# A change to a kernel

A Trainium2 kernel in Tile. Each change is traced through the code before it is run; then its result is given, and at the end why.

## The inputs

The reference program's inputs, by name, type and shape:

~~~text
L0_attn_x: float32 [16, 512, 128]
L0_attn_qkv_w: float32 [128, 128]
L0_attn_temp: float32 [16, 1]
L0_attn_out_w: float32 [128, 128]
L0_attn_out_b: float32 [128]
L0_ffn_W1: float32 [4, 128, 512]
L0_ffn_b1: float32 [4, 512]
L0_ffn_W2: float32 [4, 512, 128]
L0_ffn_b2: float32 [4, 128]
L0_ffn_Wg: float32 [128, 4]
L0_ffn_bg: float32 [4]
L1_attn_w_qkv: float32 [128, 384]
L1_attn_w_proj: float32 [128, 128]
L1_attn_b_proj: float32 [128]
L1_ffn_expert_sel: float32 [32, 128]
L1_ffn_keys: float32 [32, 128, 64]
L1_ffn_values: float32 [32, 64, 128]
~~~

## The kernel

This version passes the check below.

~~~python
from contextlib import ExitStack
import concourse.bass as bass
import concourse.tile as tile
from concourse import mybir
from concourse._compat import with_exitstack
from concourse.masks import make_identity
F32 = mybir.dt.float32
F32R = mybir.dt.float32r
BF16 = mybir.dt.bfloat16
I32 = mybir.dt.int32
AF = mybir.ActivationFunctionType
ALU = mybir.AluOpType
AX = mybir.AxisListType
PSUM = bass.MemoryType.PSUM
DRAM = bass.MemoryType.DRAM
P = 128
NB = 16
T = 4
N = T * P
H = 16
HD = 8
E0, NC0 = 4, 4
E1, NC1 = 32, 16
UE = P // E1
TOPK = 4
LN_EPS = 1e-5
SCALE = HD**-0.5
HR = 3 * HD
KS = 4 * HR
KM = KS + 8
NKZ = 4
VS = 16
BLK = 256
BT = BLK // P
GROUPS = (((0, 4), (4, 10), (10, 16)), ((0, 4), (4, 10), (10, 16)))
XG = 9
GM = max(b - a for k in GROUPS for a, b in k)
MAXBLK = GM * N // BLK + E0 - 1
RING = 5
AHEAD = 1
GATES = 4
STATS = 6
FILL = 1
LEAD_IN = 11
LEAD = 24
BANKS_GELU = {"p1": 3, "p2": 2, "acc": 1, "mi": 2}
BANKS = {"p1": 3, "p2": 3, "acc": 1, "mi": 1}
SHARED = {"pr0": "hs", "pr1": "hh", "onl": "rb", "stage": "hh", "rope": "hl"}
@with_exitstack
def macaron(ctx: ExitStack, tc: tile.TileContext, a: dict, out: bass.AP):
    nc = tc.nc
    vec, act, gps, sync = nc.vector, nc.scalar, nc.gpsimd, nc.sync
    const = ctx.enter_context(tc.tile_pool(name="const", bufs=1))
    work = ctx.enter_context(tc.tile_pool(name="work", bufs=1))
    dram = ctx.enter_context(tc.tile_pool(name="dram", bufs=1, space=DRAM))
    pools = {"work": work, "const": const}
    banks = {}
    def share_psum(**bufs):
        if banks:
            pools["psum_stack"].close()
        stack = pools["psum_stack"] = ctx.enter_context(ExitStack())
        pools["ps"] = stack.enter_context(tc.tile_pool(name="ps", bufs=1, space=PSUM, reuse_waits="tile"))
        banks.update(bufs)
    share_psum(**BANKS_GELU)
    def psum(tag, shape=(P, N), dtype=F32):
        return pools["ps"].tile(list(shape), dtype, tag=tag, name=tag, bufs=banks[tag])
    def sb(tag, shape=(P, N), dtype=F32, bufs=1, pool="work"):
        return pools[pool].tile(list(shape), dtype, tag=SHARED.get(tag, tag), name=tag, bufs=bufs)
    def bc(ap, shape):
        return ap.to_broadcast(list(shape))
    def mm(out_, lhsT, rhs, start, stop):
        nc.tensor.matmul(out_, lhsT=lhsT, rhs=rhs, start=start, stop=stop)
    def mm3(out_, w, xs, start=True, stop=True):
        mm(out_, w[1], xs[0], start, False)
        mm(out_, w[0], xs[1], False, False)
        mm(out_, w[0], xs[0], False, stop)
    x = []
    def load_x(b):
        xb = const.tile([P, T, P], F32, tag=f"x{b}", name=f"x{b}")
        sync.dma_start(out=xb, in_=a["x"][b].rearrange("(p t) d -> p t d", t=T))
        x.append(xb)
    def held(name, shape, src, dtype=F32, pool="const"):
        t = sb(name, shape, dtype, pool=pool)
        sync.dma_start(out=t, in_=src)
        return t
    def split(name, cols, src, pool="const"):
        parts = [sb(name + p, (P, cols), F32R, pool=pool) for p in "hl"]
        for c in range(0, cols, N):
            w = min(N, cols - c)
            st = sb("stage", bufs=RING)[:, :w]
            sync.dma_start(out=st, in_=src[:, c : c + w])
            hi, lo = (p[:, c : c + w] for p in parts)
            act.copy(hi, st)
            vec.tensor_tensor(lo, st, hi, ALU.subtract)
        return parts
    def swap_pool(old, new, side):
        if old:
            stacks[old].close()
        stacks[new] = ctx.enter_context(ExitStack())
        pools[new] = stacks[new].enter_context(
            tc.tile_pool(name=new, bufs=1, side=side, reuse_waits="tile")
        )
    stacks = {}
    swap_pool(None, "lanes", "left")
    swap_pool(None, "early", "right")
    for b in range(*GROUPS[0][0]):
        load_x(b)
    ident = const.tile([P, P], F32, tag="ident", name="ident")
    make_identity(nc, ident)
    identb = const.tile([P, P], BF16, tag="identb", name="identb")
    vec.tensor_copy(identb, ident)
    identr = const.tile([P, P], F32R, tag="identr", name="identr")
    vec.tensor_copy(identr, ident)
    mhalf = const.tile([P, T], F32, tag="mhalf", name="mhalf")
    gps.memset(mhalf, -0.5)
    wg = held("wg", (P, E0), a["wg"])
    bg = held("bg", (P, E0), a["bg"])
    rank = held("rank", (P, E0), a["rank"])
    below = held("below", (P, P), a["below"], BF16)
    ones = held("ones", (P, P), a["ones"], BF16)
    onesf = held("onesf", (P, T * NB), a["onesf"])
    starts = held("starts", (P, MAXBLK), a["starts"])
    b1 = held("b1", (P, NC0, E0), a["b1"])
    b2 = held("b2", (P, E0), a["b2"])
    b2h = const.tile([P, E0], F32, tag="b2h", name="b2h")
    vec.tensor_scalar(b2h, b2, 0.5, None, ALU.mult)
    zero = sb("yrow", (P, BLK), bufs=2, pool="early")
    vec.memset(zero, 0.0)
    nblk = lambda k, g: (GROUPS[k][g][1] - GROUPS[k][g][0]) * N // BLK + E0 - 1
    rows_in, rows_out = [], []
    for g in range(max(len(k) for k in GROUPS)):
        n = max(nblk(k, g) for k in range(2) if g < len(GROUPS[k]))
        rows_in.append(dram.tile([n * BLK, P], F32, tag=f"rin{g}", name=f"rin{g}"))
        rows_out.append(dram.tile([n * BLK, P], F32, tag=f"rout{g}", name=f"rout{g}"))
    def clear(g, lo, hi):
        sync.dma_start(
            out=rows_in[g][lo * BLK : hi * BLK, :].rearrange("(p r) d -> p r d", p=P),
            in_=bc(zero.rearrange("p (r d) -> p r d", d=P)[:, :1, :], (P, (hi - lo) * BLK // P, P)),
        )
    w1s = dram.tile([E0, P, 2, NC0 * P], F32, tag="w1s", name="w1s")
    def stash(e):
        st = sb("stage", bufs=RING)
        sync.dma_start(out=st, in_=a["w1"][e])
        hi = sb("hs", dtype=F32R, bufs=RING)
        act.copy(hi, st)
        lo = sb("hl", dtype=F32R, bufs=RING)
        vec.tensor_tensor(lo, st, hi, ALU.subtract)
        yield
        for i, part in enumerate((hi, lo)):
            sync.dma_start(out=w1s[e, :, i, :], in_=part.bitcast(F32))
    def normed(bs, who, where, eng=None):
        most, *small = {"s": (STATS, F32, 2, "lanes"), "g": (GATES, F32, 2, "early")}.get(who, (1, F32, 2))
        n = len(bs)
        st = sb(who + "st", (P, most, T, 6), *small)
        mv = sb(who + "mv", (P, most, T, 2), *small)
        for i, b in enumerate(bs):
            for t in range(T):
                vec.bn_stats(st[:, i, t, :], x[b][:, t, :])
                vec.bn_aggr(mv[:, i, t, :], st[:, i, t, :])
        rs = sb(who + "rs", (P, most, T), *small)
        vec.tensor_scalar(rs[:, :n, :], mv[:, :n, :, 1], LN_EPS, None, ALU.add)
        gps.tensor_tensor(rs[:, :n, :], rs[:, :n, :], bc(mhalf[:, None, :], (P, n, T)), ALU.pow)
        yield
        xns = []
        for i, b in enumerate(bs):
            tag, bufs, pool = where(i)
            xn = sb(tag, (P, T, P), bufs=bufs, pool=pool)
            for t in range(T):
                (eng or vec).tensor_scalar(
                    xn[:, t, :], x[b][:, t, :], mv[:, i, t, 0:1], rs[:, i, t : t + 1], ALU.subtract, ALU.mult
                )
            xns.append(xn)
        return xns
    def turned(xn, ring="mi"):
        tp = psum(ring, xn.shape)
        for t in range(xn.shape[1]):
            nc.tensor.transpose(tp[:, t, :], xn[:, t, :], ident)
        return tp.rearrange("p t d -> p (t d)")
    def halves(tp, tags, bufs=1, pool="work"):
        xh = sb(tags[0], tp.shape, F32R, bufs, pool)
        act.copy(xh, tp)
        xl = sb(tags[1], tp.shape, F32R, bufs, pool)
        vec.tensor_tensor(xl, tp, xh, ALU.subtract)
        return xh, xl
    def add_back(b, yt, ring="mi"):
        tp = psum(ring, (P, T, P))
        for t in range(T):
            nc.tensor.transpose(tp[:, t, :], yt[:, t * P : (t + 1) * P], ident)
        vec.tensor_tensor(x[b], tp, x[b], ALU.add)
    def abreast(gens):
        gens = list(gens)
        while gens:
            gens = [g for g in gens if next(g, StopIteration) is not StopIteration]
            yield
    def staggered(gens):
        gens, live = list(gens), []
        while gens or live:
            live += gens[:1]
            del gens[:1]
            live = [g for g in live if next(g, StopIteration) is not StopIteration]
            yield
    groups = {}
    rows = {}
    def gates(k, g, bs):
        lo, hi = GROUPS[k][g]
        if bs[0] == lo:
            groups[k, g] = {"oh": sb("oh", (P, T * GM, E0), BF16, bufs=4, pool="early")}
        oh = groups[k, g]["oh"]
        xns = yield from normed(bs, "g", lambda i: ("xg", XG, "early"))
        yield
        yield from abreast(gate(k, b, xn, oh[:, (b - lo) * T : (b - lo + 1) * T, :]) for b, xn in zip(bs, xns))
    def gate(k, b, xn, oh):
        rows[k, b] = xn
        xf = sb("xf", bufs=GATES, pool="early")
        act.copy(xf, turned(xn))
        yield
        lp = psum("mi", (P, T, E0))
        for t in range(T):
            mm(lp[:, t, :], xf[:, t * P : (t + 1) * P], wg, True, True)
        lg = sb("lg0", (P, T, E0), bufs=GATES, pool="early")
        vec.tensor_tensor(lg, lp, bc(bg[:, None, :], (P, T, E0)), ALU.add)
        yield
        mx = sb("mx0", (P, T), bufs=GATES, pool="early")
        vec.tensor_reduce(mx, lg, AX.X, ALU.max)
        eq = sb("eq0", (P, T, E0), bufs=GATES, pool="early")
        vec.tensor_tensor(eq, lg, bc(mx[:, :, None], (P, T, E0)), ALU.is_equal)
        rk = sb("rk0", (P, T, E0), bufs=GATES, pool="early")
        vec.tensor_tensor(rk, eq, bc(rank[:, None, :], (P, T, E0)), ALU.mult)
        mr = sb("mr0", (P, T), bufs=GATES, pool="early")
        vec.tensor_reduce(mr, rk, AX.X, ALU.max)
        vec.tensor_tensor(oh, rk, bc(mr[:, :, None], (P, T, E0)), ALU.is_equal)
    def place(k, g):
        lo, hi = GROUPS[k][g]
        n = (hi - lo) * T
        nb = nblk(k, g)
        oh = groups[k, g]["oh"][:, :n, :]
        flat = oh.rearrange("p n e -> p (n e)")
        cp = psum("mi", (P, 2, n, E0))
        mm(cp[:, 0, :, :].rearrange("p n e -> p (n e)"), ones, flat, True, True)
        mm(cp[:, 1, :, :].rearrange("p n e -> p (n e)"), below, flat, True, True)
        cnt = sb("cnt", (P, T * GM, E0), pool="early")[:, :n, :]
        vec.tensor_copy(cnt, cp[:, 0, :, :])
        off = sb("off", (P, T * GM, E0), pool="early")[:, :n, :]
        vec.tensor_tensor(off, cp[:, 1, :, :], cnt, ALU.subtract)
        cum = sb("cum", (P, E0, T * GM), pool="early")[:, :, :n]
        for e in range(E0):
            vec.tensor_tensor_scan(cum[:, e, :], onesf[:, :n], cnt[:, :, e], 0.0, ALU.mult, ALU.add)
        vec.tensor_tensor(off, off, cum.rearrange("p e n -> p n e"), ALU.add)
        al = sb("al", (P, E0), I32, pool="early")
        vec.tensor_scalar(al, cum[:, :, n - 1], float(BLK - 1), None, ALU.add)
        sh = BLK.bit_length() - 1
        vec.tensor_scalar(al, al, sh, sh, ALU.logical_shift_right, ALU.logical_shift_left)
        alf = sb("alf", (P, E0), pool="early")
        vec.tensor_copy(alf, al)
        st = sb("st", (P, E0), pool="early")
        vec.tensor_tensor_scan(st, onesf[:, :E0], alf, 0.0, ALU.mult, ALU.add)
        vec.tensor_tensor(st, st, alf, ALU.subtract)
        vec.tensor_tensor(off, off, bc(st[:, None, :], (P, n, E0)), ALU.add)
        vec.tensor_tensor(off, off, oh, ALU.mult)
        posf = sb("posf", (P, T * GM), pool="early")[:, :n]
        vec.tensor_reduce(posf, off, AX.X, ALU.add)
        pos = sb("pos", (P, T * GM), I32, bufs=4, pool="early")
        groups[k, g]["placed"] = vec.tensor_copy(pos[:, :n], posf)
        groups[k, g]["pos"] = pos
        ge = sb("ge", (P, MAXBLK, E0), pool="early")[:, :nb, :]
        vec.tensor_tensor(
            ge, bc(starts[:, :nb, None], (P, nb, E0)), bc(st[:, None, :], (P, nb, E0)), ALU.is_ge
        )
        ids = sb("ids", (P, MAXBLK), bufs=2, pool="early")
        vec.tensor_reduce(ids[:, :nb], ge, AX.X, ALU.add)
        idi = sb("idi", (P, MAXBLK), I32, bufs=4, pool="early")
        vec.tensor_scalar(idi[:, :nb], ids[:, :nb], -1.0, None, ALU.add)
        groups[k, g]["ids"] = idi
        vec.tensor_tensor(ge[:, :, : E0 - 1], ge[:, :, : E0 - 1], ge[:, :, 1:], ALU.subtract)
        bp = sb("bp", (P, MAXBLK, NC0 + 1, E0), pool="early")[:, :nb, :, :]
        for c in range(NC0):
            vec.tensor_tensor(bp[:, :, c, :], ge, bc(b1[:, None, c, :], (P, nb, E0)), ALU.mult)
        vec.tensor_tensor(bp[:, :, NC0, :], ge, bc(b2h[:, None, :], (P, nb, E0)), ALU.mult)
        bias = sb("bias", (P, MAXBLK, NC0 + 1), bufs=4, pool="early")
        vec.tensor_reduce(bias[:, :nb, :], bp, AX.X, ALU.add)
        groups[k, g]["bias"] = bias
    def scatter(k, g):
        lo, hi = GROUPS[k][g]
        pos = groups[k, g]["pos"]
        key = f"scatter{k}{g}"
        for b in range(lo, hi):
            for t in range(T):
                i = (b - lo) * T + t
                ins = gps.indirect_dma_start(
                    out=rows_in[g][:, :],
                    out_offset=bass.IndirectOffsetOnAxis(ap=pos[:, i : i + 1], axis=0),
                    in_=rows[k, b][:, t, :],
                    in_offset=None,
                ).ins
                if i:
                    tc.declare_no_dep(ins, group=key, reason="no two tokens have the same position")
                tc.add_to_no_dep_group(key, ins)
                yield
    def load_block(k, g, j):
        e = nc.values_load(
            groups[k, g]["ids"][0:1, j : j + 1],
            engines=[mybir.EngineType.SP],
            min_val=0,
            max_val=E0 - 1,
            skip_runtime_bounds_check_because="it counts which of the E0 experts start by then, less one",
        )
        xb = sb("xb", (P, BT, P), bufs=AHEAD + 1, pool="early")
        groups[k, g]["load"] = sync.dma_start(
            out=xb, in_=rows_in[g][j * BLK : (j + 1) * BLK, :].rearrange("(p t) d -> p t d", t=BT)
        )
        w1 = sb("bw1", (P, 2, NC0 * P), F32R, bufs=AHEAD + 1, pool="early")
        sync.dma_start(out=w1.bitcast(F32), in_=w1s[bass.ds(e, 1)].rearrange("o p k n -> p (o k) n"))
        w2 = sb("bw2", (P, NC0 * P), bufs=AHEAD + 1, pool="early")
        sync.dma_start(out=w2, in_=a["w2"][bass.ds(e, 1)].rearrange("o p n -> p (o n)"))
        return halves(turned(xb, "p2"), ("bxh", "bxl"), AHEAD + 1, "early"), (w1[:, 0, :], w1[:, 1, :]), w2
    def block(k, g, j, xs, w1, w2):
        bias = groups[k, g]["bias"]
        acc = psum("acc", (P, BLK))
        for c in range(NC0):
            hp = psum("p1", (P, BLK))
            mm3(hp, [m[:, c * P : (c + 1) * P] for m in w1], xs)
            hs = sb("hs", (P, BLK), bufs=RING)
            act.activation(hs, hp, AF.Gelu, bias=bias[:, j, c : c + 1])
            mm(acc, w2[:, c * P : (c + 1) * P], hs, c == 0, c == NC0 - 1)
        yt = sb("ysT", (P, BT, P), bufs=2, pool="early")
        act.activation(
            yt.rearrange("p t d -> p (t d)"), acc, AF.Identity, bias=bias[:, j, NC0 : NC0 + 1], scale=0.5
        )
        yr = sb("yrow", (P, BT, P), bufs=2, pool="early")
        vec.tensor_copy(yr, turned(yt, "p2").rearrange("p (t d) -> p t d", t=BT))
        sync.dma_start(out=rows_out[g][j * BLK : (j + 1) * BLK, :].rearrange("(p t) d -> p t d", t=BT), in_=yr)
    def blocks(k, g, due=()):
        n = nblk(k, g)
        due = list(due)
        for j in range(n + AHEAD):
            if len(due) <= j < n:
                due.append(load_block(k, g, j))
            if j >= AHEAD:
                block(k, g, j - AHEAD, *due.pop(0))
    def gather(k, g, b):
        pos = groups[k, g]["pos"]
        for t in range(T):
            i = (b - GROUPS[k][g][0]) * T + t
            gps.indirect_dma_start(
                out=x[b][:, t, :],
                out_offset=None,
                in_=rows_out[g][: nblk(k, g) * BLK, :],
                in_offset=bass.IndirectOffsetOnAxis(ap=pos[:, i : i + 1], axis=0),
                compute_op=ALU.add,
            )
    def stats(bs):
        xns = yield from normed(bs, "s", lambda i: lane_ring(i, 0))
        yield
        yield from abreast(stat(*c) for c in zip(bs, xns, range(STATS)))
    def lane_ring(lane, i):
        if lane < 2:
            return f"s{i}", 2, "work"
        if lane < 4:
            return ("hh", "hl")[lane - 2], RING, "work"
        return f"f{lane}{i}", 1, "lanes"
    def stat(b, xn, lane):
        def buf(tag, shape=(P, N), dtype=F32):
            if tag in ("s0", "s1", "s2", "s3", "s4"):
                ring, bufs, pool = lane_ring(lane, int(tag[1]))
                return sb(ring, shape, dtype, bufs, pool)
            return sb(tag, shape, dtype, STATS, "lanes")
        tp = turned(xn)
        xh = buf("s1", dtype=F32R)
        act.copy(xh, tp)
        xl = buf("s2", dtype=F32R)
        vec.tensor_tensor(xl, tp, xh, ALU.subtract)
        xs = (xh, xl)
        yield
        wp = psum("mi")
        mm3(wp, wtok, xs)
        wsq = buf("s4")
        ss = buf("ss", (P, 1))
        act.activation(wsq, wp, AF.Square, accum_out=ss)
        w = buf("s3")
        vec.tensor_copy(w, wp)
        yield
        rn = buf("rn", (P, 1))
        vec.tensor_scalar(rn, ss, 1e-24, None, ALU.max)
        vec.reciprocal(rn, rn)
        hn = buf("hn", (P, H))
        vec.tensor_scalar(hn, headt, rn, None, ALU.mult)
        yield
        sp = psum("mi", (P, T, H))
        for t in range(T):
            mm(sp[:, t, :], wsq[:, t * P : (t + 1) * P], hn, True, True)
        mx = buf("mxs", (P, T))
        vec.tensor_reduce(mx, sp, AX.X, ALU.max)
        ex = buf("exs", (P, T, H))
        vec.tensor_tensor(ex, sp, bc(mx[:, :, None], (P, T, H)), ALU.subtract)
        act.activation(ex, ex, AF.Exp)
        yield
        den = buf("dens", (P, T))
        vec.tensor_reduce(den, ex, AX.X, ALU.add)
        rden = buf("rdens", (P, T))
        vec.reciprocal(rden, den)
        pi = buf("pi", (P, T, H))
        vec.tensor_tensor(pi, ex, bc(rden[:, :, None], (P, T, H)), ALU.mult)
        pix = buf("s0", (P, T * H, HD))
        vec.tensor_copy(pix, bc(pi.rearrange("p t h -> p (t h)")[:, :, None], (P, T * H, HD)))
        yield
        tp = turned(pix.rearrange("p (t h) d -> p t (h d)", t=T))
        pit = buf("s2")
        spi = buf("spi", (P, 1))
        act.activation(pit, tp, AF.Copy, accum_out=spi)
        prod = buf("s1")
        dr = buf("dr", (P, 1))
        vec.scalar_tensor_tensor(prod, pit, 1.0, wsq, ALU.mult, ALU.mult, accum_out=dr)
        rp = buf("rp", (P, 1))
        vec.tensor_scalar(rp, spi, 1e-8, None, ALU.add)
        vec.reciprocal(rp, rp)
        at = buf("at", (P, 1))
        vec.tensor_scalar(at, dr, rp, 1.0, ALU.mult, ALU.add)
        vec.reciprocal(at, at)
        ot = buf("s4")
        vec.scalar_tensor_tensor(ot, w, at, pit, ALU.mult, ALU.mult)
        yield
        yp = psum("mi")
        mm(yp, wout, ot, True, True)
        yt = buf("s1")
        act.activation(yt, yp, AF.Identity, bias=bout, scale=-1.0)
        yield
        add_back(b, yt)
    relu_in = {}
    def relu_prep(b):
        (xn,) = yield from normed((b,), "r", lambda i: ("s0", 2, "work"))
        yield
        tp = turned(xn)
        xs = halves(tp, ("s1", "s2"), 2)
        xf = sb("s4", bufs=2)
        act.copy(xf, tp)
        yield
        lp = psum("mi", (P, T, E1))
        for t in range(T):
            mm(lp[:, t, :], xf[:, t * P : (t + 1) * P], wsel, True, True)
        g = sb("g", (P, T, E1 + TOPK))
        vec.memset(g[:, :, E1:], -1.0)
        act.activation(g[:, :, :E1], lp, AF.Sigmoid)
        yield
        top = sb("top", (P, T, 8))
        rest = sb("rest", (P, T, E1 + TOPK))
        for t in range(T):
            vec.max(top[:, t, :], g[:, t, :E1])
        vec.memset(top[:, :, TOPK:], -1.0)
        yield
        for t in range(T):
            vec.match_replace(rest[:, t, :], top[:, t, :], g[:, t, :], 0.0)
        yield
        gf = sb("gf", (P, T, E1))
        vec.tensor_tensor(gf, g[:, :, :E1], rest[:, :, :E1], ALU.subtract)
        gs = sb("gs", (P, T, 3, E1), BF16)
        vec.tensor_copy(gs[:, :, 0, :], gf)
        vec.tensor_tensor(gf, gf, gs[:, :, 0, :], ALU.subtract)
        vec.tensor_copy(gs[:, :, 1, :], gf)
        vec.tensor_tensor(gs[:, :, 2, :], gf, gs[:, :, 1, :], ALU.subtract)
        yield
        tp = psum("mi", (3 * E1, N), BF16)
        for t in range(T):
            nc.tensor.transpose(tp[:, t * P : (t + 1) * P], gs[:, t, :, :].rearrange("p k e -> p (k e)"), identb)
        gt = sb("gt", (3 * E1, N), BF16)
        act.copy(gt, tp)
        yield
        gp = psum("mi")
        mm(gp, sel1, gt, True, True)
        gate_ = sb("s3", bufs=2)
        act.copy(gate_, gp)
        relu_in[b] = (xs, gate_)
    def relu(b, hurried):
        xs, gate_ = relu_in.pop(b)
        acc = psum("acc")
        for c in range(NC1):
            hp = psum("p1")
            mm3(hp, [w[:, c * P : (c + 1) * P] for w in keys], xs)
            hg = sb("hs", bufs=RING)
            vec.scalar_tensor_tensor(hg, hp, 0.0, gate_, ALU.max, ALU.mult)
            hh = sb("hh", dtype=F32R, bufs=RING)
            act.copy(hh, hg)
            hl = sb("hl", dtype=F32R, bufs=RING)
            (vec if hurried or c % 4 == 3 else gps).tensor_tensor(hl, hg, hh, ALU.subtract)
            mm3(acc, [w[:, c * P : (c + 1) * P] for w in vals], (hh, hl), c == 0, c == NC1 - 1)
            yield
        yt = sb("yt", bufs=2)
        act.activation(yt, acc, AF.Copy, scale=0.5)
        add_back(b, yt, "p2")
    def store(b):
        sync.dma_start(out=out[b].rearrange("(p t) d -> p t d", t=T), in_=x[b])
    pads = {}
    def make_pads():
        swap_pool("early", "late", "right")
        late = pools["late"]
        pat = late.tile([P, 4], F32, tag="pat", name="pat")
        sync.dma_start(out=pat, in_=a["pat"])
        for i in range(2):
            t = late.tile([P, T, H + 1, VS], F32, tag=f"v{i}", name=f"v{i}")
            gps.memset(t, 0.0)
            gps.memset(t[:, :, :, HD : HD + 1], 1.0)
            pads[f"v{i}"] = t
            yield
        for i in range(NKZ):
            for j in range(4):
                t = late.tile([KM, N], F32R, tag=f"kz{i}{j}", name=f"kz{i}{j}")
                gps.memset(t[:KS, :].bitcast(F32), 0.0)
                vec.tensor_copy(t[KS:KM, :], bc(pat[KS:KM, j : j + 1], (KM - KS, N)))
                pads[f"kz{i}{j}"] = t
                yield
    ready = {}
    def attn_prep(b):
        (xn,) = yield from normed((b,), "a", lambda i: ("s0", 2, "work"), eng=gps)
        yield
        xs = halves(turned(xn), ("s4", "s0"), 2)
        yield
        d = ready[b] = {}
        for n in ("q", "k"):
            t12 = []
            for part, tab in ((n, wts["cos"]), (n + "s", wts["sin"])):
                pp = psum("mi")
                mm3(pp, wts[part], xs)
                t = sb("rope", bufs=RING)
                vec.tensor_tensor(t, pp, tab, ALU.mult)
                t12.append(t)
                yield
            f = t12[0]
            gps.tensor_tensor(f, f, t12[1], ALU.add)
            h = sb("qkh", dtype=F32R, bufs=2, pool="late")
            act.copy(h, f)
            lo = sb("qkl", dtype=F32R, pool="late")
            gps.tensor_tensor(lo, f, h, ALU.subtract)
            dt = dram.tile([H, HR, N], F32, tag=f"{n}d", name=f"{n}d", bufs=2)
            for i, s in enumerate((h, h, lo) if n == "q" else (h, lo, h)):
                gps.dma_start(out=dt[:, i * HD : (i + 1) * HD, :], in_=s.bitcast(F32))
            d[n] = dt
            yield
        vp = pads[f"v{b % 2}"]
        wv = wts["v"]
        vps = psum("mi", (P, T, P))
        for t in range(T):
            tok = slice(t * P, (t + 1) * P)
            mm(vps[:, t, :], xs[1][:, tok], wv[0], True, False)
            mm(vps[:, t, :], xs[0][:, tok], wv[1], False, False)
            mm(vps[:, t, :], xs[0][:, tok], wv[0], False, True)
        for t in range(T):
            act.copy(vp[:, t, :H, :HD], vps[:, t, :].rearrange("p (h d) -> p h d", d=HD))
    units = {}
    def load_unit(u):
        b, g = divmod(u, 4)
        d = ready[b]
        qt = sb("qt", (KM, N), F32R, bufs=NKZ, pool="late")
        sync.dma_start(out=qt[:KS, :].bitcast(F32), in_=d["q"][4 * g : 4 * g + 4].rearrange("h r n -> (h r) n"))
        kz = []
        for j in range(4):
            t = pads[f"kz{u % NKZ}{j}"]
            sync.dma_start(out=t[HR * j : HR * (j + 1), :].bitcast(F32), in_=d["k"][4 * g + j])
            kz.append(t)
        units[u] = qt, kz
    def maxima(u):
        qt, kz = units[u]
        mneg = sb("mneg", (P, T, 4), bufs=3, pool="late")
        for t in range(T):
            for j in range(4):
                sp = psum("p1")
                mm(sp, qt[:KS, t * P : (t + 1) * P], kz[j][:KS, :], True, True)
                vec.tensor_reduce(mneg[:, t, j : j + 1], sp, AX.X, ALU.max, negate=True)
                if t < T - 1 or j < 3:
                    yield
        mh = sb("mh", (P, T, 4, 2), F32R, bufs=3, pool="late")
        vec.tensor_copy(mh[:, :, :, 0], mneg)
        vec.tensor_tensor(mh[:, :, :, 1], mneg, mh[:, :, :, 0], ALU.subtract)
        tp = psum("mi", (8, N), F32R)
        for t in range(T):
            nc.tensor.transpose(tp[:, t * P : (t + 1) * P], mh[:, t, :, :].rearrange("p j k -> p (j k)"), identr)
        act.copy(qt[KS:KM, :], tp)
        yield
    behind = []
    accs = {}
    def score(u, kt, j):
        qt, kz = units[u]
        sp = psum("p2")
        mm(sp, kz[j][:KM, kt * P : (kt + 1) * P], qt[:KM, :], True, True)
        pr = sb(f"pr{kt % 2}", bufs=RING)
        act.activation(pr, sp, AF.Exp, scale=SCALE)
        behind.append((u, kt, j, pr))
    def products(od):
        four = behind[:4]
        del behind[:4]
        u, kt = four[0][:2]
        b, g = divmod(u, 4)
        if kt == 0:
            accs[u] = psum("acc")
        acc = accs[u]
        with tc.manual_schedule(engines={mybir.EngineType.PE}):
            for *_, j, pr in reversed(four):
                vh = pads[f"v{b % 2}"][:, kt, 4 * g + j : 4 * g + j + 2, :].rearrange("p h d -> p (h d)")
                mm(acc[32 * j : 32 * j + 32, :], vh, pr, kt == 0, kt == T - 1)
        if kt == T - 1:
            os = sb("os", bufs=2, pool="late")
            act.copy(os, accs.pop(u))
            act.dma_start(out=od[b][g], in_=os)
    def attn_end(b, od):
        rows_ = od.rearrange("g (j r) n -> (g j) r n", r=32)
        ov = sb("ov", pool="late")
        gps.dma_start(out=ov, in_=rows_[:, :HD, :])
        den = sb("den", (P, N // HD), pool="late")
        gps.dma_start(out=den, in_=rows_[:, HD, :].rearrange("h (c w) -> h c w", c=HD))
        vec.reciprocal(den, den)
        rd = dram.tile([H, N], F32, tag="rd", name="rd", bufs=2)
        gps.dma_start(out=rd.rearrange("h (c w) -> h c w", c=HD), in_=den)
        rb = sb("rb", pool="late")
        gps.dma_start(out=rb, in_=bc(rd[:, None, :], (H, HD, N)))
        gps.tensor_tensor(ov, ov, rb, ALU.mult)
        oh = sb("onh", dtype=F32R, pool="late")
        act.copy(oh, ov)
        ol = sb("onl", dtype=F32R, pool="late")
        gps.tensor_tensor(ol, ov, oh, ALU.subtract)
        yield
        yp = psum("mi")
        mm3(yp, wts["proj"], (oh, ol))
        yt = sb("yt", bufs=2)
        act.activation(yt, yp, AF.Identity, bias=wts["bproj"])
        yield
        add_back(b, yt)
    def run(gen):
        for _ in gen:
            pass
    def abreast_of(group, most):
        lo, hi = group
        n = -(-(hi - lo) // most)
        cuts = [lo + (hi - lo) * i // n for i in range(n + 1)]
        return [range(p, q) for p, q in zip(cuts, cuts[1:])]
    def relus(hurried=0, after=None, beside=(), from_=0):
        beside = iter(beside)
        run(relu_prep(0))
        yield
        for b in range(NB):
            prep = relu_prep(b + 1) if b + 1 < NB else iter(())
            for _ in relu(b, b < hurried):
                next(prep, None)
                if b >= from_:
                    next(beside, None)
            run(prep)
            if after:
                after(b)
            yield
        run(beside)
    nk = [len(k) for k in GROUPS]
    run(abreast(gates(0, 0, (b,)) for b in range(*GROUPS[0][0])))
    place(0, 0)
    clear(0, 0, rows_in[0].shape[0] // BLK)
    run(scatter(0, 0))
    hold = ExitStack()
    hold.enter_context(tc.issue_after(groups[0, 0]["placed"].ins))
    stashed = [stash(e) for e in range(E0)]
    for gen in stashed:
        next(gen)
    for b in range(GROUPS[0][0][1], NB):
        load_x(b)
    run(abreast(stashed))
    due = [load_block(0, 0, 0)]
    with tc.issue_after(groups[0, 0]["load"].ins):
        for g in range(1, len(rows_in)):
            clear(g, 0, rows_in[g].shape[0] // BLK)
    wtok = split("wtok", P, a["wtok"])
    temp = held("temp", (P, H), a["temp"])
    heads = held("heads", (P, H), a["heads"])
    headt = const.tile([P, H], F32, tag="headt", name="headt")
    vec.tensor_tensor(headt, heads, temp, ALU.mult)
    wout = held("wout", (P, P), a["wout"])
    bout = held("bout", (P, 1), a["bout"])
    wsel = held("wsel", (P, E1), a["wsel"])
    sel1 = held("sel1", (3 * E1, P), a["sel1"], BF16)
    def gathered(k, g):
        for b in range(*GROUPS[k][g]):
            gather(k, g, b)
    carry = []
    for g in range(1, nk[0]):
        for bs in abreast_of(GROUPS[0][g], GATES):
            run(abreast([gates(0, g, bs)] + carry))
            carry = []
        place(0, g)
        carry = [scatter(0, g)]
    hold.close()
    for g in range(nk[0]):
        if g == nk[0] - 1:
            run(abreast(carry))
            carry = []
        blocks(0, g, due)
        due = ()
        last = None
        for bs in abreast_of(GROUPS[0][g], STATS):
            for b in bs:
                gather(0, g, b)
            run(abreast([stats(bs)] + carry + ([gates(1, g, last)] if last else [])))
            carry, last = [], bs
        for bs in abreast_of((last[0], last[-1] + 1), GATES):
            run(gates(1, g, bs))
        place(1, g)
        carry = [scatter(1, g)]
    run(abreast(carry))
    swap_pool("lanes", "weights", "left")
    keys = split("keys", NC1 * P, a["keys"], pool="weights")
    vals = split("vals", NC1 * P, a["vals"], pool="weights")
    nu, ns = 4 * NB, 64 * NB
    agenda = {}
    wts = {}
    ods = {}
    maxs = (s for u in range(nu) for s in maxima(u))
    taken = 0
    loaded = 0
    def spread(gen, steps):
        for s in steps:
            agenda.setdefault(s, []).append(gen)
    def load_to(n):
        nonlocal loaded
        while loaded < min(n, nu):
            load_unit(loaded)
            loaded += 1
    def take(n):
        nonlocal taken
        while taken < min(n, ns):
            next(maxs, None)
            taken += 1
    def lead_in():
        yield from make_pads()
        for n in ("q", "qs", "k", "ks", "v", "proj"):
            wts[n] = split("w" + n, P, a["w" + n], pool="late")
            yield
        for n, shape in (("bproj", (P, 1)), ("cos", (P, N)), ("sin", (P, N))):
            wts[n] = held(n, shape, a[n], pool="late")
        for b in range(1, NB):
            spread(attn_prep(b), [64 * b - 100 + 4 * i for i in range(9)] + [64 * b - 48])
        for _ in attn_prep(0):
            yield
            yield
        for s in sorted(k for k in agenda if k < 0):
            for gen in agenda[s]:
                next(gen, None)
            yield
        load_to(NKZ - 1)
        yield
        for n in range(0, LEAD, 2):
            take(n + 2)
            yield
    first = relus(FILL, beside=lead_in(), from_=LEAD_IN)
    for g in range(nk[1]):
        if g == nk[1] - 1:
            next(first)
        blocks(1, g)
        if g == nk[1] - 1:
            share_psum(**BANKS)
            for _ in range(FILL):
                next(first)
        gathered(1, g)
    run(first)
    for s in range(ns):
        u, n = divmod(s, 16)
        if s % 64 == 0:
            ods[s // 64] = dram.tile([4, P, N], F32, tag="od", name="od", bufs=2)
        score(u, *divmod(n, 4))
        for gen in agenda.get(s, ()):
            next(gen, None)
        if n == 2:
            load_to(u + NKZ)
        take(s + 1 + LEAD)
        if len(behind) > 7:
            products(ods)
            if (s - 7) % 64 == 60:
                spread(attn_end((s - 7) // 64, ods[(s - 7) // 64]), (s + 1, s + 25, s + 28))
        if s == ns - 48:
            second = relus(after=store)
            next(second)
    while behind:
        products(ods)
    end = attn_end(NB - 1, ods[NB - 1])
    next(end)
    for s in sorted(k for k in agenda if k >= ns):
        for gen in agenda[s]:
            next(gen, None)
    next(second)
    run(end)
    run(second)
def _constants():
    import ml_dtypes
    import numpy as np
    f = np.float32
    inv = f(1.0) / f(10000.0) ** (np.arange(0, HD, 2, dtype=f) / f(HD)) * f(3.0)
    ang = np.arange(N, dtype=f)[:, None] * inv[None, :]
    tabs = []
    for v, sign in ((np.cos(ang), 1.0), (np.sin(ang), -1.0)):
        v = v.astype(f).reshape(P, T, HD // 2, 1) * np.array([sign, 1.0], f)
        v = v.reshape(P, T, HD).transpose(2, 1, 0).reshape(HD, N)
        tabs.append(np.tile(v, (H, 1)))
    sel1 = np.zeros((3, E1, P), f)
    for e in range(E1):
        sel1[:, e, e * UE : (e + 1) * UE] = 1.0
    heads = np.zeros((P, H), f)
    heads[np.arange(P), np.arange(P) // HD] = 1.0
    pat = np.zeros((P, 4), f)
    for j in range(4):
        pat[KS + 2 * j : KS + 2 * j + 2, j] = 1.0
    return {
        "cos": tabs[0],
        "sin": tabs[1],
        "below": np.triu(np.ones((P, P), f), 1).astype(ml_dtypes.bfloat16),
        "ones": np.ones((P, P), ml_dtypes.bfloat16),
        "onesf": np.ones((P, T * NB), f),
        "starts": np.tile(np.arange(MAXBLK, dtype=f) * BLK, (P, 1)),
        "sel1": sel1.reshape(3 * E1, P).astype(ml_dtypes.bfloat16),
        "heads": heads,
        "pat": pat,
        "rank": np.tile(np.arange(E0, 0, -1, dtype=f), (P, 1)),
    }
def kernel(**inputs):
    import numpy as np
    import concourse.bacc as bacc
    from concourse.bass_utils import run_bass_kernel_spmd
    v = {k: np.asarray(t) for k, t in inputs.items()}
    wqkv = v["L1_attn_w_qkv"].reshape(P, 3, P)
    swapped = wqkv.reshape(P, 3, P // 2, 2)[:, :, :, ::-1].reshape(P, 3, P)
    laid = {
        "x": v["L0_attn_x"],
        "wtok": v["L0_attn_qkv_w"].T,
        "temp": np.broadcast_to(v["L0_attn_temp"].reshape(1, H), (P, H)),
        "wout": v["L0_attn_out_w"].T,
        "bout": v["L0_attn_out_b"].reshape(P, 1),
        "w1": v["L0_ffn_W1"],
        "b1": v["L0_ffn_b1"].reshape(E0, NC0, P).transpose(2, 1, 0),
        "w2": v["L0_ffn_W2"].reshape(E0, NC0, P, P).transpose(0, 2, 1, 3).reshape(E0, P, NC0 * P),
        "b2": v["L0_ffn_b2"].T,
        "wg": v["L0_ffn_Wg"],
        "bg": np.broadcast_to(v["L0_ffn_bg"].reshape(1, E0), (P, E0)),
        "wq": wqkv[:, 0],
        "wqs": swapped[:, 0],
        "wk": wqkv[:, 1],
        "wks": swapped[:, 1],
        "wv": wqkv[:, 2],
        "wproj": v["L1_attn_w_proj"],
        "bproj": v["L1_attn_b_proj"].reshape(P, 1),
        "wsel": v["L1_ffn_expert_sel"].T,
        "keys": v["L1_ffn_keys"].reshape(E1, P, NC1, UE).transpose(1, 2, 0, 3).reshape(P, NC1 * P),
        "vals": v["L1_ffn_values"].reshape(E1, NC1, UE, P).transpose(0, 2, 1, 3).reshape(P, NC1 * P),
        **_constants(),
    }
    nc = bacc.Bacc("TRN2", target_bir_lowering=False, num_devices=1)
    arrays, aps = {}, {}
    for name, t in laid.items():
        t = np.ascontiguousarray(t)
        arrays[f"in_{name}"] = t
        aps[name] = nc.dram_tensor(f"in_{name}", t.shape, mybir.dt.from_np(t.dtype), kind="ExternalInput").ap()
    out = nc.dram_tensor("out", (NB, N, P), F32, kind="ExternalOutput").ap()
    with tile.TileContext(nc, schedule_with_timeline_sim=True) as tc:
        macaron(tc, aps, out)
    r = run_bass_kernel_spmd(nc, [arrays], core_ids=[0])
    return r.results[0]["out"]
~~~

## The check

Each version is built for the chip and then run in the instruction-level simulator with its race detector on. The run must end, and the outputs must be finite and agree with the reference within bounds. A version can fail by a data race, a semaphore race, a deadlock, NaN or inf, wrong values, a read of memory that it has not written, or a refusal by the build. The simulator fills memory that was never written with NaN and refuses most reads of bytes that still belong to an earlier tile. Tile gives a tile its slot at its first write; tiles of one tag take their slots in the order in which the code first writes them, while other ready work may be reordered; a deadlock over slots is found when the kernel is built. The race detector takes semaphore waits and drains, with what follows from them, as order. Queue order serves between TensorE's matmuls and transposes, except in the row-tile case below; on another engine it does not order a compute instruction's write after an earlier compute instruction's read, whatever the distance. It also counts as data races, when nothing orders them, two engines on one PSUM bank and 32-partition quadrant, reads included; two matmuls from different row tiles of one tiling mode into one bank and quadrant; and two Pool instructions in which different Q7 cores both read or both write the same 16 partitions, the cores being counted from each operand's start partition. A wait on an engine's compute instruction covers its earlier compute instructions. Most reads of SBUF or PSUM bytes last written under another tensor's name are refused, padding included.

## Change 1, to the kernel above

~~~diff
--- before.py
+++ after.py
@@ -37,7 +37,9 @@
 GM = max(b - a for k in GROUPS for a, b in k)
 MAXBLK = GM * N // BLK + E0 - 1
 RING = 5
-AHEAD = 1
+AHEAD = 2
+CLEAR = 3
+PAIR = 1
 GATES = 4
 STATS = 6
 FILL = 1
@@ -137,21 +139,16 @@
             out=rows_in[g][lo * BLK : hi * BLK, :].rearrange("(p r) d -> p r d", p=P),
             in_=bc(zero.rearrange("p (r d) -> p r d", d=P)[:, :1, :], (P, (hi - lo) * BLK // P, P)),
         )
-    w1s = dram.tile([E0, P, 2, NC0 * P], F32, tag="w1s", name="w1s")
+    w1s = sb("w1s", (P, E0, 2, NC0 * P), F32R, pool="early")
     def stash(e):
         st = sb("stage", bufs=RING)
         sync.dma_start(out=st, in_=a["w1"][e])
-        hi = sb("hs", dtype=F32R, bufs=RING)
-        act.copy(hi, st)
-        lo = sb("hl", dtype=F32R, bufs=RING)
-        vec.tensor_tensor(lo, st, hi, ALU.subtract)
-        yield
-        for i, part in enumerate((hi, lo)):
-            sync.dma_start(out=w1s[e, :, i, :], in_=part.bitcast(F32))
+        act.copy(w1s[:, e, 0, :], st)
+        vec.tensor_tensor(w1s[:, e, 1, :], st, w1s[:, e, 0, :], ALU.subtract)
     def normed(bs, who, where, eng=None):
-        most, *small = {"s": (STATS, F32, 2, "lanes"), "g": (GATES, F32, 2, "early")}.get(who, (1, F32, 2))
+        most, *small = {"s": (PAIR, F32, 4, "lanes"), "g": (GATES, F32, 3, "early")}.get(who, (1, F32, 2))
         n = len(bs)
-        st = sb(who + "st", (P, most, T, 6), *small)
+        st = sb(who + "st", (P, most, T, 6), F32, 1, *small[2:])
         mv = sb(who + "mv", (P, most, T, 2), *small)
         for i, b in enumerate(bs):
             for t in range(T):
@@ -201,34 +198,37 @@
             yield
     groups = {}
     rows = {}
-    def gates(k, g, bs):
+    def gates(k, g, bs, ring=lambda i: ("xf", GATES, "early")):
         lo, hi = GROUPS[k][g]
         if bs[0] == lo:
             groups[k, g] = {"oh": sb("oh", (P, T * GM, E0), BF16, bufs=4, pool="early")}
         oh = groups[k, g]["oh"]
         xns = yield from normed(bs, "g", lambda i: ("xg", XG, "early"))
         yield
-        yield from abreast(gate(k, b, xn, oh[:, (b - lo) * T : (b - lo + 1) * T, :]) for b, xn in zip(bs, xns))
-    def gate(k, b, xn, oh):
+        yield from abreast(
+            gate(k, g, b, xns[i], oh[:, (b - lo) * T : (b - lo + 1) * T, :], ring(i)) for i, b in enumerate(bs)
+        )
+    def gate(k, g, b, xn, oh, ring):
         rows[k, b] = xn
-        xf = sb("xf", bufs=GATES, pool="early")
+        xf = sb(ring[0], bufs=ring[1], pool=ring[2])
         act.copy(xf, turned(xn))
         yield
         lp = psum("mi", (P, T, E0))
         for t in range(T):
             mm(lp[:, t, :], xf[:, t * P : (t + 1) * P], wg, True, True)
-        lg = sb("lg0", (P, T, E0), bufs=GATES, pool="early")
+        lg = sb("lg0", (P, T, E0), bufs=STATS, pool="early")
         vec.tensor_tensor(lg, lp, bc(bg[:, None, :], (P, T, E0)), ALU.add)
         yield
-        mx = sb("mx0", (P, T), bufs=GATES, pool="early")
+        mx = sb("mx0", (P, T), bufs=STATS, pool="early")
         vec.tensor_reduce(mx, lg, AX.X, ALU.max)
-        eq = sb("eq0", (P, T, E0), bufs=GATES, pool="early")
+        eq = sb("eq0", (P, T, E0), bufs=STATS, pool="early")
         vec.tensor_tensor(eq, lg, bc(mx[:, :, None], (P, T, E0)), ALU.is_equal)
-        rk = sb("rk0", (P, T, E0), bufs=GATES, pool="early")
+        rk = sb("rk0", (P, T, E0), bufs=STATS, pool="early")
         vec.tensor_tensor(rk, eq, bc(rank[:, None, :], (P, T, E0)), ALU.mult)
-        mr = sb("mr0", (P, T), bufs=GATES, pool="early")
+        mr = sb("mr0", (P, T), bufs=STATS, pool="early")
         vec.tensor_reduce(mr, rk, AX.X, ALU.max)
-        vec.tensor_tensor(oh, rk, bc(mr[:, :, None], (P, T, E0)), ALU.is_equal)
+        ins = vec.tensor_tensor(oh, rk, bc(mr[:, :, None], (P, T, E0)), ALU.is_equal)
+        groups[k, g].setdefault("chosen", []).append(ins)
     def place(k, g):
         lo, hi = GROUPS[k][g]
         n = (hi - lo) * T
@@ -309,7 +309,9 @@
             out=xb, in_=rows_in[g][j * BLK : (j + 1) * BLK, :].rearrange("(p t) d -> p t d", t=BT)
         )
         w1 = sb("bw1", (P, 2, NC0 * P), F32R, bufs=AHEAD + 1, pool="early")
-        sync.dma_start(out=w1.bitcast(F32), in_=w1s[bass.ds(e, 1)].rearrange("o p k n -> p (o k) n"))
+        sync.dma_start(
+            out=w1.bitcast(F32), in_=w1s.bitcast(F32)[:, bass.ds(e, 1), :, :].rearrange("p o k n -> p (o k) n")
+        )
         w2 = sb("bw2", (P, NC0 * P), bufs=AHEAD + 1, pool="early")
         sync.dma_start(out=w2, in_=a["w2"][bass.ds(e, 1)].rearrange("o p n -> p (o n)"))
         return halves(turned(xb, "p2"), ("bxh", "bxl"), AHEAD + 1, "early"), (w1[:, 0, :], w1[:, 1, :]), w2
@@ -329,14 +331,18 @@
         yr = sb("yrow", (P, BT, P), bufs=2, pool="early")
         vec.tensor_copy(yr, turned(yt, "p2").rearrange("p (t d) -> p t d", t=BT))
         sync.dma_start(out=rows_out[g][j * BLK : (j + 1) * BLK, :].rearrange("(p t) d -> p t d", t=BT), in_=yr)
-    def blocks(k, g, due=()):
+    def blocks(k, g, beside=()):
         n = nblk(k, g)
-        due = list(due)
+        due = []
+        beside = iter(beside)
         for j in range(n + AHEAD):
-            if len(due) <= j < n:
+            if j < n:
                 due.append(load_block(k, g, j))
+                with tc.issue_after(groups[k, g]["load"].ins):
+                    next(beside, None)
             if j >= AHEAD:
                 block(k, g, j - AHEAD, *due.pop(0))
+        run(beside)
     def gather(k, g, b):
         pos = groups[k, g]["pos"]
         for t in range(T):
@@ -348,10 +354,11 @@
                 in_offset=bass.IndirectOffsetOnAxis(ap=pos[:, i : i + 1], axis=0),
                 compute_op=ALU.add,
             )
-    def stats(bs):
-        xns = yield from normed(bs, "s", lambda i: lane_ring(i, 0))
-        yield
-        yield from abreast(stat(*c) for c in zip(bs, xns, range(STATS)))
+    def stats(g, bs, first):
+        xns = yield from normed(bs, "s", lambda i: lane_ring(first + i, 0))
+        yield
+        yield from abreast(stat(*c) for c in zip(bs, xns, range(first, STATS)))
+        yield from gates(1, g, bs, lambda i: lane_ring(first + i, 2))
     def lane_ring(lane, i):
         if lane < 2:
             return f"s{i}", 2, "work"
@@ -648,20 +655,20 @@
     nk = [len(k) for k in GROUPS]
     run(abreast(gates(0, 0, (b,)) for b in range(*GROUPS[0][0])))
     place(0, 0)
-    clear(0, 0, rows_in[0].shape[0] // BLK)
-    run(scatter(0, 0))
-    hold = ExitStack()
-    hold.enter_context(tc.issue_after(groups[0, 0]["placed"].ins))
-    stashed = [stash(e) for e in range(E0)]
-    for gen in stashed:
-        next(gen)
     for b in range(GROUPS[0][0][1], NB):
         load_x(b)
-    run(abreast(stashed))
-    due = [load_block(0, 0, 0)]
-    with tc.issue_after(groups[0, 0]["load"].ins):
-        for g in range(1, len(rows_in)):
-            clear(g, 0, rows_in[g].shape[0] // BLK)
+    clear(0, 0, rows_in[0].shape[0] // BLK)
+    ahead = [gates(0, 1, bs) for bs in abreast_of(GROUPS[0][1], GATES)]
+    for i, gen in enumerate(ahead):
+        with tc.issue_after(groups[0, 0]["chosen"][1].ins if i == 0 else groups[0, 0]["placed"].ins):
+            next(gen)
+    run(scatter(0, 0))
+    with tc.issue_after(groups[0, 0]["placed"].ins):
+        for e in range(E0):
+            stash(e)
+        for gen in ahead:
+            run(gen)
+    place(0, 1)
     wtok = split("wtok", P, a["wtok"])
     temp = held("temp", (P, H), a["temp"])
     heads = held("heads", (P, H), a["heads"])
@@ -674,28 +681,24 @@
     def gathered(k, g):
         for b in range(*GROUPS[k][g]):
             gather(k, g, b)
-    carry = []
-    for g in range(1, nk[0]):
-        for bs in abreast_of(GROUPS[0][g], GATES):
-            run(abreast([gates(0, g, bs)] + carry))
-            carry = []
-        place(0, g)
-        carry = [scatter(0, g)]
-    hold.close()
+    blocks(0, 0, beside=(clear(g, j, min(j + CLEAR, n)) for g in (1, 2) for n in (rows_in[g].shape[0] // BLK,) for j in range(0, n, CLEAR)))
+    run(scatter(0, 1))
+    for bs in abreast_of(GROUPS[0][2], GATES):
+        run(gates(0, 2, bs))
+    place(0, 2)
+    carry = [scatter(0, 2)]
     for g in range(nk[0]):
         if g == nk[0] - 1:
             run(abreast(carry))
             carry = []
-        blocks(0, g, due)
-        due = ()
-        last = None
+        if g:
+            blocks(0, g)
         for bs in abreast_of(GROUPS[0][g], STATS):
             for b in bs:
                 gather(0, g, b)
-            run(abreast([stats(bs)] + carry + ([gates(1, g, last)] if last else [])))
-            carry, last = [], bs
-        for bs in abreast_of((last[0], last[-1] + 1), GATES):
-            run(gates(1, g, bs))
+            run(abreast(carry))
+            carry = []
+            run(abreast(stats(g, bs[i : i + PAIR], i) for i in range(0, len(bs), PAIR)))
         place(1, g)
         carry = [scatter(1, g)]
     run(abreast(carry))
~~~

### Trace

1. Hunks in order.
- Constants: `AHEAD` 1→2, new `CLEAR = 3`, `PAIR = 1`.
- `w1s` moves from DRAM to SBUF pool "early", F32R, shape (128, 4, 2, 512); `stash` writes it directly.
- `normed`: "s" uses `PAIR` with 4 bufs, "g" has 3 bufs, `st` tiles have 1 buf.
- `gates`/`gate`: ring argument for `xf`; small tags go to `bufs=STATS`; records "chosen".
- `load_block`: `bw1` is loaded SBUF→SBUF from `w1s` at register index `e`.
- `blocks`: `beside` iterator under `issue_after`.
- `stats`: one batch per generator, followed by `gates(1, g, ...)` on `lane_ring(lane, 2)`.
- Driver: new order of clears, gates, `place`, `scatter`, `blocks`.

2. SBUF growth, bytes per partition. `w1s` is 4·2·512·4 = 16384. One more slot each: `xb` 1024, `bw1` 4096, `bw2` 2048, `bxh` and `bxl` 1024 each, 9216 in all. Small gate tags add under 1 KiB. Growth is about 25.5 KiB in "early".

Does the first phase fit?
- const: `x` 32768, idents and constants about 4.3 KiB with `wtok`, `wout`; roughly 37 KiB.
- work: `hs`, `hh`, `hl` 5×2 KiB each = 30; `s0`..`s4` 2×2 KiB each = 20; `yt` 4; `g`, `rest`, `gf`, `gs`, `gt` about 4; roughly 58 KiB.
- lanes: `f4i`, `f5i` 10×2 KiB = 20, small tags about 5; 25 KiB.
- early: `xg` 18, `xf` 8, `w1s` 16, `bw1` 12, `bw2` 6, `xb`/`bxh`/`bxl` 9, `yrow` 2, `ysT` 2, small about 6; 79 KiB.

That sums to about 199 KiB, under the roughly 208 KiB usable that the Trainium skill, "SBUF — State Buffer", gives for trn2.

3. Second phase. `swap_pool("lanes", "weights", "left")` runs before `blocks(1, g)`, while "early" stays open until `make_pads`. `keys` and `vals` are 2 parts × 2048 × 4 B each: 32768 B in total for both pairs? Recount: one part is 2048·4 = 8192 B, four parts give 32768. Sum 37 + 58 + 32 + 79 = 206 KiB. This is within 5 KiB of the limit, so bytes follow.

4. Bytes, without padding.
- const: x 32768; ident 512, identb 256, identr 512, mhalf 16, wg/bg/rank 48, below 256, ones 256, onesf 256, starts 60, b1 64, b2/b2h 32, wtok 1024, temp/heads/headt 192, wout 512, bout 4, wsel 128, sel1 256: 37152.
- work: 30720 + 20480 + yt 4096 + g 576 + rest 576 + top 128 + gf 512 + gs 768 + gt 1024 + r/a stats 2×(96+64+32) = 384: 59264.
- weights: 32768.
- early: xg 18432, xf 8192, w1s 16384, bw1 12288, bw2 6144, xb/bxh/bxl 9216, yrow 2048, ysT 2048, oh 768, gst 384, gmv 384, grs 192, gate tags 1344, cnt/off/cum 1152, posf/pos 480, ge 240, ids/idi 360, bp 1200, bias 1200, al/alf/st 48: 82504.

Total 211688 against about 212,800, leaving about 1,100 B. About 70 small slots padded to 32 B take perhaps 500 B more. It fits narrowly; the exact limit is only approximate, so a refusal for space stays possible. The same sum for the first phase: lanes 20480 + exs/pi 3072 + hn 384 + nine small tags of 6 slots near 1700 + stats near 400 = about 26000, below the 32768 of weights.

5. `w1s` writes and read. `act.copy(w1s[:, e, 0, :], st)` then the subtract into part 1, for e = 0..3, all traced before `blocks(0, 0)`. All 16384 B are written before the first `load_block`. The DMA has F32 on both sides, so no cast, and SP may issue it. Partition stays dim 0; `e` in 0..3 offsets by 4096 B within the row. Whether the builder accepts a register offset on an SBUF-side source: the Trainium skill does not say. Open as a build risk.

6. `xg` ring, 9 slots. Batches 0–3 take four slots, released by `scatter(0, 0)`. Batches 4–9 take six: five free slots, and batch 9 needs batch 0's slot, released by `scatter(0, 0)`, traced before `run(gen)` and dependent only on `place(0, 0)` and `clear(0, 0)`. `ahead[1]`'s first step only computes statistics. Batches 10–15 need slots of 1–3 and 4–6, freed by `scatter(0, 1)`, traced earlier. In the loop for g = 0, `carry` (`scatter(0, 2)`) now runs before `stats`; batches 0–3 of k = 1 reuse slots of 7–9 and 10, all scattered earlier in the trace. For g = 1, 2 the carry also precedes. No cycle here.

7. `pos`, `idi`, `bias`, `oh` have 4 bufs. Order: (0,0), (0,1), (0,2), (1,0), (1,1), (1,2). (1,1) reuses (0,0), done after `gather(0, 0)`; (1,2) reuses (0,1), done. Closed.

8. Clears as `beside`. `rows_in[1]` and `[2]` have 6·512/256 + 3 = 15 blocks: j = 0, 3, 6, 9, 12, ten DMAs, against nblk(0,0) = 11 loads. They are traced before `scatter(0, 1)`, which orders after those of `rows_in[1]`. They read `zero`, a `yrow` tile with 2 bufs. `block` 0 takes the second slot; block 1 needs `zero`'s slot, released after the last clear. Block 1 is traced at j = 3; clears 4..9 are traced later, each with an edge after load j on SP.

9. Follow that. The last clear, number 9, is issued after the `xb` load of block 9. `xb` has 3 bufs: load 9 needs the slot of `xb` 6, released by `turned(xb)` and indirectly `halves`: the transposes of block 6 need a `p2` bank (2 bufs). `p2` tiles in trace order: loads 0, 1, 2, then block 0's `turned(yt)`, load 3, block 1's `turned(yt)`, load 4, block 2's, and so on. Block 1's `p2` tile is released by `vec.tensor_copy(yr, ...)`, which needs a `yrow` slot.

10. Slots of `yrow`: `zero` holds A. Block 0's `yr` takes B and frees it when its store completes. If slots come from a free pool, block 1's `yr` takes B after that store; the ring runs on one slot. Tile hands a slot at first write from whichever is released, so block 1 waits for block 0's store on SP. That store does not depend on any later load or clear. Step 8's claim that block 1 needs `zero`'s slot is corrected: B suffices, and no cycle forms. Under strict rotation the chain of step 9 would close: `bxh` 9... load 9 → `xb` 6 → `p2` → `yr` 1 → clear 9.

11. Lanes in `stats`. Six generators run in lockstep. Lanes 0, 1 share `s{i}` with 2 bufs. Lanes 2, 3 put every `s{i}` buffer on `hh` or `hl`, 5 slots: peak live is wsq, w, pix, pit, prod = 5, with xn, xh, xl released earlier. The added `xf` comes after `add_back`, when all are released. `smv`/`srs` have 4 bufs for 6 lanes: lane 4's `mv` waits on lane 0's `xn`, which needs only an `s0` slot and lane 0's `rs`. Likewise `gmv` with 3 bufs waits on `xg` slots already freed. `sst`, `gst` with one buf serialise on VectorE. With lane 0 first, `bs[0] == lo` creates `groups[1, g]` before other lanes read it. `zip` with `range(first, STATS)` is nonempty for first ≤ 5.

12. `issue_after` edges. "chosen"[1] exists (four gates); the later statistics, stash and gates follow `placed` on VectorE, none feeding it. The subtract in `stash` uses `stage` slots free at that time. `gather` precedes `stats`, `add_back` precedes `gates(1)`, so values keep their order.

13. Weighing. No fault is certain. The riskiest new access is the register-indexed read of `w1s`, closed for content by the four `stash(e)` calls before `blocks(0, 0)`. Possible faults: a build refusal on the thin space margin or that DMA form, then a slot deadlock around `zero`. The forecast is a pass, with moderate confidence.

Verdict before the run: it passes the check (chance of passing: 57 in 100).

### Result

The version passed the check.

## Why change 1 passed

A near version deadlocked:

~~~text
DeadlockException: Deadlock detected!
Tile g_8368 (needed by I-8369, InstMemset from kernel.py::446) is waiting for a slot of tag 'g' (without tag= or offset=, a tile's tag is its name) of pool 'work' (bufs=1); all of that tag's slots are held by g_7450.
Tile xf_3898 (needed by I-3904, InstTensorCopy from kernel.py::212) is waiting for a slot of tag 'xf' (without tag= or offset=, a tile's tag is its name) of pool 'early' (bufs=4); all of that tag's slots are held by xf_3870, xf_3877, xf_3884, xf_3891.
[cut]
~~~

From that version to this one:

~~~diff
--- before.py
+++ after.py
@@ -199,5 +199,5 @@
     groups = {}
     rows = {}
-    def gates(k, g, bs):
+    def gates(k, g, bs, ring=lambda i: ("xf", GATES, "early")):
         lo, hi = GROUPS[k][g]
         if bs[0] == lo:
@@ -206,8 +206,10 @@
         xns = yield from normed(bs, "g", lambda i: ("xg", XG, "early"))
         yield
-        yield from abreast(gate(k, g, b, xn, oh[:, (b - lo) * T : (b - lo + 1) * T, :]) for b, xn in zip(bs, xns))
-    def gate(k, g, b, xn, oh):
+        yield from abreast(
+            gate(k, g, b, xns[i], oh[:, (b - lo) * T : (b - lo + 1) * T, :], ring(i)) for i, b in enumerate(bs)
+        )
+    def gate(k, g, b, xn, oh, ring):
         rows[k, b] = xn
-        xf = sb("xf", bufs=GATES, pool="early")
+        xf = sb(ring[0], bufs=ring[1], pool=ring[2])
         act.copy(xf, turned(xn))
         yield
@@ -215,14 +217,14 @@
         for t in range(T):
             mm(lp[:, t, :], xf[:, t * P : (t + 1) * P], wg, True, True)
-        lg = sb("lg0", (P, T, E0), bufs=GATES, pool="early")
+        lg = sb("lg0", (P, T, E0), bufs=STATS, pool="early")
         vec.tensor_tensor(lg, lp, bc(bg[:, None, :], (P, T, E0)), ALU.add)
         yield
-        mx = sb("mx0", (P, T), bufs=GATES, pool="early")
+        mx = sb("mx0", (P, T), bufs=STATS, pool="early")
         vec.tensor_reduce(mx, lg, AX.X, ALU.max)
-        eq = sb("eq0", (P, T, E0), bufs=GATES, pool="early")
+        eq = sb("eq0", (P, T, E0), bufs=STATS, pool="early")
         vec.tensor_tensor(eq, lg, bc(mx[:, :, None], (P, T, E0)), ALU.is_equal)
-        rk = sb("rk0", (P, T, E0), bufs=GATES, pool="early")
+        rk = sb("rk0", (P, T, E0), bufs=STATS, pool="early")
         vec.tensor_tensor(rk, eq, bc(rank[:, None, :], (P, T, E0)), ALU.mult)
-        mr = sb("mr0", (P, T), bufs=GATES, pool="early")
+        mr = sb("mr0", (P, T), bufs=STATS, pool="early")
         vec.tensor_reduce(mr, rk, AX.X, ALU.max)
         ins = vec.tensor_tensor(oh, rk, bc(mr[:, :, None], (P, T, E0)), ALU.is_equal)
@@ -357,5 +359,5 @@
         yield
         yield from abreast(stat(*c) for c in zip(bs, xns, range(first, STATS)))
-        yield from gates(1, g, bs)
+        yield from gates(1, g, bs, lambda i: lane_ring(first + i, 2))
     def lane_ring(lane, i):
         if lane < 2:
~~~

The tightest place is the tail of `stats`. With `PAIR = 1`, groups 1 and 2 run six generators in lockstep, and each ends in `gates(1, g, ...)`. All six `xf` copies are traced before any gate matmul reads one, and lane 0's `lp` takes its `mi` slot only after the transposes of all six lanes have taken theirs, so more than four `xf` tiles are wanted at once. The deciding rule comes from the code's trace order together with the check's slot rule: a tile takes a slot at its first write, in written order per tag.

The near version left `xf = sb("xf", bufs=GATES, pool="early")`: four slots for six lanes. The message shows exactly that: `xf_3898` waits while `xf_3870, xf_3877, xf_3884, xf_3891` hold all four. The rest of the cycle is cut; it likely closes through the two `mi` banks, which lanes 4 and 5 hold with transposes awaiting an `xf` slot while lane 0's `lp` needs one. The wait on tag 'g' is likely downstream.

The line `gates(1, g, bs, lambda i: lane_ring(first + i, 2))` gives each lane a slot: lanes 0, 1 share `s2` (2 bufs), lanes 2, 3 use `hh`, `hl`, lanes 4, 5 `f42`, `f52`, whose earlier tiles are finished by then. `lg0` at `bufs=STATS` covers the six tiles live across the next `yield`. The original kernel never ran more than `GATES` gates abreast.

The trace in hindsight. Step 11 decided it: the lane rings are free when `xf` arrives. It missed why the ring argument exists (six gates abreast against four `xf` slots) and never checked `lg0`'s six bufs. Its peak of five live tiles is one too many: the transposes finish reading `pix` before `pit` is written, so at most four are live and the five slots still suffice. Step 6 slips too: the `xg` slots of batches 1–3 are freed by `scatter(0, 0)`, and only those of 4–6 by `scatter(0, 1)`; both are traced earlier, so its conclusion stands. Step 8's "block 1 needs `zero`'s slot" is false, as step 10 corrected: the second slot sufficed. Step 10 rested on a guess about free-slot allocation; the pass settles it, since the cycle of step 9 did not form. Also settled for build and simulator: the space margin (211688 B recounts correctly) and the register-indexed DMA from SBUF `w1s`. The chip: not run.

To carry over. When a stage is moved inside generators that run in lockstep, count the tiles of each tag first written before the earliest release across all lanes, and compare that with the tag's `bufs`.
